# Feed-forward start-up and tile pipeline reordered: centring moved to GpSimd, first quantised-tile transpose moved into the attention tail, inner transposes split in two

A Trainium2 kernel in raw Bass, reviewed for correctness before it was run.

## The reference

~~~python
import numpy as np
import jax
import jax.numpy as jnp
def _softmax(x, axis=-1):
    return jax.nn.softmax(x, axis=axis)
def _gelu(x):
    return jax.nn.gelu(x, approximate=True)
def _silu(x):
    return jax.nn.silu(x)
def _sigmoid(x):
    return jax.nn.sigmoid(x)
def _layernorm(x, axis=-1, eps=1e-05):
    m = jnp.mean(x, axis=axis, keepdims=True)
    v = jnp.var(x, axis=axis, keepdims=True)
    return (x - m) / jnp.sqrt(v + eps)
def _scatter_add(tgt, idx, src, axis=0):
    return tgt.at[idx].add(src)
def _segment_sum(src, seg, n):
    return jax.ops.segment_sum(src, seg, n)
kernel_name = 'mk_seq_preln_d1_jaxref_r8_09df77'
def setup_inputs(seed: int=0):
    np.random.seed(seed)
    _w = jnp.asarray
    def _L0_attn_setup():
        import jax, jax.numpy as jnp
        import numpy as np
        HIDDEN = 512
        HEADS = 32
        D_K = HIDDEN // HEADS
        key = jax.random.key(seed)
        ks = jax.random.split(key, 5)
        scale = 1.0 / np.sqrt(HIDDEN)
        x = jax.random.normal(ks[0], (2, 256, HIDDEN), dtype=jnp.float32)
        w_q = jax.random.uniform(ks[1], (HIDDEN, HIDDEN), jnp.float32, -scale, scale)
        w_k = jax.random.uniform(ks[2], (HIDDEN, HIDDEN), jnp.float32, -scale, scale)
        w_v = jax.random.uniform(ks[3], (HIDDEN, HIDDEN), jnp.float32, -scale, scale)
        w_o = jax.random.uniform(ks[4], (HIDDEN, HIDDEN), jnp.float32, -scale, scale)
        return {'x': x, 'w_q': w_q, 'w_k': w_k, 'w_v': w_v, 'w_o': w_o}
    _L0_attn_in = _L0_attn_setup()
    def _L0_ffn_setup():
        import jax, jax.numpy as jnp
        import numpy as np
        import math
        SQRT7 = math.sqrt(7.0)
        EPS = 1e-05
        def int4_quant(x):
            beta = jnp.mean(jnp.abs(x), axis=-1, keepdims=True)
            x_q = jnp.clip(jnp.round(x * SQRT7 / (beta + EPS)), -8, 7)
            return x_q * (beta * SQRT7) / SQRT7
        def int8_quant(x):
            gamma = jnp.max(jnp.abs(x), axis=-1, keepdims=True)
            x_q = jnp.clip(jnp.round(x * 127.0 / (gamma + EPS)), -128, 127)
            return x_q * gamma / 127.0
        def bitlinear(x, w, scale):
            w_mean = jnp.mean(jnp.abs(w))
            w_q = jnp.clip(jnp.round(w / (w_mean + EPS)), -1.0, 1.0)
            w_eff = w_q * w_mean * scale
            return jnp.einsum('...i,oi->...o', x, w_eff)
        key = jax.random.key(seed)
        ks = jax.random.split(key, 4)
        H, I = (512, 1376)
        B, S = (2, 256)
        x = jax.random.normal(ks[0], (B, S, H), dtype=jnp.float32)
        w_gate = jax.random.uniform(ks[1], (I, H), jnp.float32, -1.0, 1.0) / np.sqrt(H)
        w_up = jax.random.uniform(ks[2], (I, H), jnp.float32, -1.0, 1.0) / np.sqrt(H)
        w_down = jax.random.uniform(ks[3], (H, I), jnp.float32, -1.0, 1.0) / np.sqrt(I)
        ones = jnp.ones((1,), jnp.float32)
        return {'x': x, 'w_gate': w_gate, 'w_up': w_up, 'w_down': w_down, 's_gate': ones, 's_up': ones, 's_down': ones}
    _L0_ffn_in = _L0_ffn_setup()
    _d = {'L0_attn_x': _L0_attn_in['x'], 'L0_attn_w_q': _L0_attn_in['w_q'], 'L0_attn_w_k': _L0_attn_in['w_k'], 'L0_attn_w_v': _L0_attn_in['w_v'], 'L0_attn_w_o': _L0_attn_in['w_o'], 'L0_ffn_w_gate': _L0_ffn_in['w_gate'], 'L0_ffn_w_up': _L0_ffn_in['w_up'], 'L0_ffn_w_down': _L0_ffn_in['w_down'], 'L0_ffn_s_gate': _L0_ffn_in['s_gate'], 'L0_ffn_s_up': _L0_ffn_in['s_up'], 'L0_ffn_s_down': _L0_ffn_in['s_down']}
    _x0 = _d['L0_attn_x']
    _d['L0_attn_x'] = jax.random.normal(jax.random.fold_in(jax.random.key(seed), 1), (2, 1024, 512), dtype=_x0.dtype)
    del _x0
    return _d
def reference(L0_attn_x, L0_attn_w_q, L0_attn_w_k, L0_attn_w_v, L0_attn_w_o, L0_ffn_w_gate, L0_ffn_w_up, L0_ffn_w_down, L0_ffn_s_gate, L0_ffn_s_up, L0_ffn_s_down):
    def _L0_attn_ref(x, w_q, w_k, w_v, w_o):
        import jax, jax.numpy as jnp
        import numpy as np
        HIDDEN = 512
        HEADS = 32
        D_K = HIDDEN // HEADS
        B, S, _ = x.shape
        def proj(w):
            y = jnp.einsum('bsd,ed->bse', x, w)
            return y.reshape(B, S, HEADS, D_K).transpose(0, 2, 1, 3)
        q, k, v = (proj(w_q), proj(w_k), proj(w_v))
        scores = jnp.einsum('bhqd,bhkd->bhqk', q, k) / jnp.sqrt(jnp.float32(D_K))
        attn = jax.nn.softmax(scores, axis=-1)
        out = jnp.einsum('bhqk,bhkd->bhqd', attn, v)
        out = out.transpose(0, 2, 1, 3).reshape(B, S, HIDDEN)
        return jnp.einsum('bse,oe->bso', out, w_o)
    def _L0_ffn_ref(x, w_gate, w_up, w_down, s_gate, s_up, s_down):
        import jax, jax.numpy as jnp
        import numpy as np
        import math
        SQRT7 = math.sqrt(7.0)
        EPS = 1e-05
        def int4_quant(x):
            beta = jnp.mean(jnp.abs(x), axis=-1, keepdims=True)
            x_q = jnp.clip(jnp.round(x * SQRT7 / (beta + EPS)), -8, 7)
            return x_q * (beta * SQRT7) / SQRT7
        def int8_quant(x):
            gamma = jnp.max(jnp.abs(x), axis=-1, keepdims=True)
            x_q = jnp.clip(jnp.round(x * 127.0 / (gamma + EPS)), -128, 127)
            return x_q * gamma / 127.0
        def bitlinear(x, w, scale):
            w_mean = jnp.mean(jnp.abs(w))
            w_q = jnp.clip(jnp.round(w / (w_mean + EPS)), -1.0, 1.0)
            w_eff = w_q * w_mean * scale
            return jnp.einsum('...i,oi->...o', x, w_eff)
        xq = int4_quant(x)
        gate = bitlinear(xq, w_gate, s_gate)
        up = bitlinear(xq, w_up, s_up)
        gate = jnp.square(jax.nn.relu(gate))
        inter = int8_quant(up * gate)
        return bitlinear(inter, w_down, s_down)
    x = L0_attn_x
    x = x + _L0_attn_ref(_layernorm(x, axis=-1), L0_attn_w_q, L0_attn_w_k, L0_attn_w_v, L0_attn_w_o)
    x = x + _L0_ffn_ref(_layernorm(x, axis=-1), L0_ffn_w_gate, L0_ffn_w_up, L0_ffn_w_down, L0_ffn_s_gate, L0_ffn_s_up, L0_ffn_s_down)
    return x
_drawn_inputs = setup_inputs
def setup_inputs(seed=0):
    import zlib
    import numpy as np
    out = dict(_drawn_inputs(seed))
    spreads = {}
    factors = {}
    for name, (base, spread) in spreads.items():
        noise = np.random.default_rng([zlib.crc32(name.encode()), seed]).standard_normal(out[name].shape)
        drawn = base * np.exp(spread * noise) if base else spread * noise
        out[name] = jnp.asarray(drawn.astype(out[name].dtype))
    for name, factor in factors.items():
        out[name] = (out[name] * factor).astype(out[name].dtype)
    return out
~~~

## The kernel before

This version passed the check below.

Parts that the change does not touch are left out, as marked.

~~~python
from contextlib import ExitStack
import numpy as np
import concourse.bass as bass
from concourse import mybir
ALU = mybir.AluOpType
ACT = mybir.ActivationFunctionType
AX = mybir.AxisListType
F32 = mybir.dt.float32
BF16 = mybir.dt.bfloat16
FP16 = mybir.dt.float16
I32 = mybir.dt.int32
I16 = mybir.dt.int16
P = 128
BATCH, SEQ, HID = 2, 1024, 512
HEADS, DK = 32, 16
INTER = 1376
LN_EPS = 1e-5
Q_EPS = 1e-5
SQRT7 = float(np.sqrt(7.0))
MAGIC = 12582912.0
INT_BIAS = 16384.0
MAGIC16 = MAGIC + INT_BIAS
TOK = BATCH * SEQ
TILES = TOK // P
BT = SEQ // P
KT = HID // P
SH = P // DK
SUPERS = BATCH * HEADS // SH
SPB = HEADS // SH
GH = 4
HALF = 512
KEYT = SEQ // P
STEPS = 4 * KEYT
EARLY_TRANSPOSES = {4: 8, 5: 10, 6: 12, 7: 14}
AHEAD = 16
SIDE = 64
PAIRS = SH // 2
ROWS = 3 * DK
AUG = ROWS + 2
AUX_HIGH, AUX_LOW = 32768.0, 8.0
HALF_RANGE = 32768.0
EXPONENT = 0x7F800000
IT = (INTER + P - 1) // P
ILAST = INTER - (IT - 1) * P
MEAN_BANK = 7
LATE = 1
ROWS_AT = 1
UNIT_TILES = 4 * KEYT + 1
PIECES = 16
WEIGHT_LOADS = (None, 13, 20)
WEIGHT_SUMS = (None, 14, 21)
WEIGHT_MEANS = (None, 17, 24)
WEIGHT_ROUNDS = (None, 17, 24)
WEIGHT_SIGNS = (None, 18, 25)
WO_SUMS, WO_TOTAL, WO_ROOT, WO_SCALES, WO_PARTS = 3, 4, 5, 6, 7
NORM_TOTAL, NORM_PSUM, NORM_SUM, NORM_ROOT, NORM_OWN, NORM_POWER, NORM_SCALE, NORM_PRODUCT, NORM_BACK = range(1, 10)
TINY = 1e-30
JOBS = 4 * SUPERS
UNITS = 4 * SUPERS
UNIT_ITEMS = 32
SUP_ITEMS = 4 * UNIT_ITEMS
JOBS_AHEAD = 6
S_BANKS, T_BANK, T_BANKS, AV_BANK, JOB_BANK = 3, 3, 3, 6, 7
X_SCALE = 1024.0
W_SCALE = 16.0
CHAIN = (1, 0, 2)
NORM_BANK = (7, 6, 3)
CHUNKS = ((0, 512), (512, 512), (1024, INTER - 1024))
NCH = len(CHUNKS)
WCOL = KT * INTER
DCOL = IT * HID
XRING = 8
TAIL = 16
def build(nc, x, wqT, wkT, wvT, woT, wgT, wuT, wdT, s_gate, s_up, s_down, out):
    ctx = ExitStack()
    with ctx:
        def sb(name, shape, dt):
            return ctx.enter_context(nc.sbuf_tensor(name, shape, dt))
        def sem(name):
            return ctx.enter_context(nc.semaphore(name))
        parts_d = nc.dram_tensor("parts_d", [SUPERS, 2, SH, 2, DK, SEQ], FP16, kind="Internal").ap()
        att_d = nc.dram_tensor("att_d", [BATCH, 2 * DK, SH, SPB, SEQ], F32, kind="Internal").ap()
        rden_d = nc.dram_tensor("rden_d", [BATCH, SH, SPB, SEQ], F32, kind="Internal").ap()
        XV = sb("XV", [P, 4, 4096], F32)
        QK = sb("QK", [P, 2, PAIRS, 2, SEQ], FP16)
        PB = sb("PB", [P, 3, GH, HALF], F32)
# ... lines 87 to 91 left out
        OS = sb("OS", [P, 2, HALF], F32)
# ... lines 93 to 133 left out
        bq = sb("bq", [P, 2, 3], F32)
        agu = sb("agu", [P, 2, 3], F32)
        hmx = sb("hmx", [P, 2, 4], F32)
        hm = sb("hm", [P, 2, 4], F32)
        fbag = sb("fbag", [P, TILES, 2], F32)
        frstd = sb("frstd", [P, TILES], F32)
        def xin(t):
            if t < 4:
                return PB[:, 0, t]
            if t < BT:
                return XV[:, 3, (t - 4) * HID:(t - 3) * HID]
            return XV[:, 2, (t - BT) * HID:(t - BT + 1) * HID]
        xnr = PB[:, 1]
        tern = [tg[:, :, :].rearrange("p k n -> p (k n)"), tu[:, :, :].rearrange("p k n -> p (k n)"),
                td[:, :, :].rearrange("p k n -> p (k n)")]
        QUARTERS = (INTER, INTER, DCOL // 4)
        DQ = DCOL // 4
# ... lines 151 to 170 left out
        junk = XV[:, 0, 2560:3072]
        def wo_part(part, g):
            if g == 0:
                return spl[:, part, 2, :]
# ... lines 175 to 191 left out
        ps = ctx.enter_context(nc.psum_tensor("ps", [P, 8, 512], F32))
# ... lines 193 to 219 left out
        num_in = [sem(f"num_in{b}") for b in range(2)]
        rdn_in = [sem(f"rdn_in{b}") for b in range(2)]
        den_rec, rden_out = sem("den_rec"), sem("rden_out")
        xr_in = [sem(f"xr_in{r}") for r in range(XRING)]
        att_ready, o_psum, x2_ready, f_stats = sem("att_ready"), sem("o_psum"), sem("x2_ready"), sem("f_stats")
        f_bn, f_var, f_rs, xh_ready, x_abs = sem("f_bn"), sem("f_var"), sem("f_rs"), sem("xh_ready"), sem("x_abs")
        q_step, xq_ready, xq_psum, xq_copy = sem("q_step"), sem("xq_ready"), sem("xq_psum"), sem("xq_copy")
        g_psum, u_psum, rel_ready, sq_ready = sem("g_psum"), sem("u_psum"), sem("rel_ready"), sem("sq_ready")
        h_ready, hm_step, hs_ready, y_ready = sem("h_ready"), sem("hm_step"), sem("hs_ready"), sem("y_ready")
        hmx_ready, hw_ready, agu_ready, gu_step, magic_set = (sem("hmx_ready"), sem("hw_ready"), sem("agu_ready"),
                                                              sem("gu_step"), sem("magic_set"))
        qt_psum, qt_copy, d_psum, o_ready = sem("qt_psum"), sem("qt_copy"), sem("d_psum"), sem("o_ready")
        out_done = [sem(f"out_done{r}") for r in range(4)]
# ... lines 233 to 277 left out
        PRODUCTS = ((0, 0), (0, 1), (1, 0))
# ... lines 279 to 295 left out
        def pe_mean(pe, w):
            pe.wait_ge(w_tot, w + 1)
            if w > 0:
                pe.wait_ge(job_copy, min(JOBS, WEIGHT_MEANS[w] + JOBS_AHEAD))
            nc.tensor.matmul(ps[:, mean_bank(w), 8 * w:8 * w + 1], ones[:], wtot[:, w:w + 1], start=True, stop=True)\
                .then_inc(w_psum, 1)
# ... lines 302 to 405 left out
        def pe_superunit(pe, sup, last):
# ... lines 407 to 514 left out
                    score(3)
                    tile(3)
                    values()
                if last and step >= TAIL:
                    pe_attention_out(pe, (step - TAIL) // 2, range(step % 2 * 6, step % 2 * 6 + 6))
            if last:
                for step in range(STEPS - LATE, STEPS):
                    pe_av(pe, sup, step)
        def out_bank(t):
            return t % 2 if t < BT else 0
        OUT_PIECES = 3 * SPB
        def pe_attention_out(pe, t, pieces=range(OUT_PIECES)):
            for m in pieces:
                g, (a, b) = m // 3, PRODUCTS[m % 3]
                if m == 0:
                    pe.wait_ge(att_ready, t + 1)
                    if t == 0:
                        pe.wait_ge(wo_low, SPB)
                        pe.wait_ge(s_used, SUP_ITEMS * SUPERS)
                    elif t < BT:
                        pe.wait_ge(x2_ready, max(1, t - 1))
                    else:
                        pe.wait_ge(x2_ready, t)
                last = nc.tensor.matmul(ps[:, out_bank(t), :], attp[:, t % 2, a, g, :], wo_part(b, g),
                                        start=(m == 0), stop=(m == OUT_PIECES - 1))
                if m == OUT_PIECES - 1:
                    last.then_inc(o_psum, 1)
        def pe_xq_transpose(pe, t):
            pe.wait_ge(xq_ready, t + 1)
            if t >= 2:
                pe.wait_ge(qt_copy, (t - 1) * 2)
            dst = ps[:, 1, :].bitcast(BF16)
            for k in range(KT):
                last = nc.tensor.transpose(dst[:, k * P:(k + 1) * P], xh16[:, t % 2, k * P:(k + 1) * P], identb[:])
            last.then_inc(xq_psum, 1)
        def pe_gate_up(pe, t, c):
            if c == 0:
                pe.wait_ge(xq_copy, t + 1)
            n, (at, width) = t * NCH + c, CHUNKS[c]
            for w, bank, done, used in ((tg, 2, g_psum, rel_ready), (tu, 4, u_psum, h_ready)):
                if n >= 2:
                    pe.wait_ge(used, n - 1)
                for k in range(KT):
                    last = nc.tensor.matmul(ps[:, bank + n % 2, 0:width], xqT[:, t % 2, k, :],
                                            w[:, k, at:at + width], start=(k == 0), stop=(k == KT - 1))
                last.then_inc(done, 1)
        def pe_inner_transpose(pe, t):
            pe.wait_ge(y_ready, t + 1)
            if t >= 1:
                pe.wait_ge(qt_copy, t * 2)
            for k in (8, 9, 10, 0, 1, 2, 3, 4, 5, 6, 7):
                n = P if k < IT - 1 else ILAST
                dst = ps[:, 6, :].bitcast(BF16)[0:n, k * P:(k + 1) * P] if k < 8 else \
                    ps[:, 1, :].bitcast(BF16)[0:n, (k - 4) * P:(k - 3) * P]
                last = nc.tensor.transpose(dst, hin16[:, t % 2, k * P:k * P + n], identb[:])
                if k in (10, 7):
                    last.then_inc(qt_psum, 1)
        def pe_down(pe, t):
            pe.wait_ge(qt_copy, t * 2 + 2)
            if t >= 1:
                pe.wait_ge(o_ready, t)
            for k in range(IT):
                n = P if k < IT - 1 else ILAST
                last = nc.tensor.matmul(ps[:, 7, :], qiT[0:n, t % 2, k, :], td[0:n, k, :],
                                        start=(k == 0), stop=(k == IT - 1))
            last.then_inc(d_psum, 1)
        def tile_at(t):
            return 0 <= t < TILES
        @block.tensor
        def _(pe):
# ... lines 585 to 594 left out
            for n in range(JOBS_AHEAD):
                for m in range(3 * KT):
                    pe_job(pe, n, m)
                if n == 0:
                    pe.wait_ge(xt_copy, BT)
                    pe.wait_ge(xl_ready, BT)
                    pe_norm(pe, 2)
                if n == 3:
                    pe.wait_ge(s_in, 48)
                    nc.tensor.matmul(ps[:, 4, 0:3], ones[0:1, :], srow[:], start=True, stop=True).then_inc(s_psum3, 1)
            pe.wait_ge(ident_ok, 3)
            item = 0
# ... lines 607 to 618 left out
                        if item == 44:
                            pe_max_rows(pe, 0)
                if t == 9:
                    pe_mean(pe, 0)
            for sup in range(SUPERS):
                pe_superunit(pe, sup, sup == SUPERS - 1)
            pe.wait_ge(os_copy, UNITS)
            pe.wait_ge(s_used, SUP_ITEMS * SUPERS)
            pe.wait_ge(rows_used, UNITS)
            pe.wait_ge(x2_ready, BT)
            for w in range(3):
                pe.wait_ge(w_tern[w], PIECES if w else 4)
            pe.wait_ge(w_fac, 3)
            pe_xq_transpose(pe, 0)
            for p in range(TILES + 1):
                if tile_at(p):
                    pe_gate_up(pe, p, 0)
                    pe_gate_up(pe, p, 1)
                if tile_at(p - 1):
                    pe_inner_transpose(pe, p - 1)
                if tile_at(p):
                    pe_gate_up(pe, p, 2)
                if tile_at(p + 1):
                    pe_xq_transpose(pe, p + 1)
                if p + 2 >= BT and tile_at(p + 2):
                    pe_attention_out(pe, p + 2)
                if tile_at(p - 1):
                    pe_down(pe, p - 1)
        def act_tile_copy(act, t):
            b = t // BT
# ... lines 649 to 674 left out
        def act_abs(act, w, m):
            half = m // (PIECES // 2)
            if m % (PIECES // 2) == 0:
                act.wait_ge(raw_in[w][half], 48 if (w, half) == (2, 1) else 32)
                if m == 0:
                    act.wait_ge(w_low, 5)
# ... lines 681 to 688 left out
        def act_ternary_gate(act, q):
            act.wait_ge(magic_set, 2)
            act.wait_ge(w_round[0], q + 1)
            nc.scalar.activation(ternq(0, q), raw(0, q), ACT.Sign, bias=magic_neg[:]).then_inc(w_tern[0], 1)
        def act_ternary(act, w, m):
            act.wait_ge(w_round[w], m // 4 + 1)
            nc.scalar.activation(piece(ternq, w, m), piece(raw, w, m), ACT.Sign, bias=magic_neg[:]).then_inc(w_tern[w], 1)
        def act_out_weight_squares(act, g):
            act.wait_ge(wo_in, 64)
# ... lines 698 to 722 left out
        def act_sums(act, at):
            act.wait_ge(av_done, KEYT * (at + 1))
            act.wait_ge(os_out[at % 2], 16 * (at // 2 + 1))
            nc.scalar.activation(OS[:, at % 2, :], ps[:, AV_BANK, :], ACT.Copy).then_inc(os_copy, 1)
        def act_rows(act, at):
            act.wait_ge(rows_psum, at + 1)
            act.wait_ge(nm_in[at % 2], 32 * (at // 2 + 1))
            nc.scalar.activation(nmT[:, at % 2, :], ps[0:2 * GH, rows_bank(at), :].bitcast(FP16)[:, 0:HALF],
                                 ACT.Copy).then_inc(rows_used, 1)
        def act_superunit(act, sup, last):
            for step in range(STEPS):
# ... lines 734 to 742 left out
                act_exp(act, sup, step, 3)
                if r == 1 and at + 1 < UNITS:
                    act_rows(act, at + 1)
                if last and step in (22, 24):
                    act_abs_x(act, (step - 22) // 2)
            if last:
                act_sums(act, UNITS - 1)
        def act_abs_x(act, t):
            act.wait_ge(xh_ready, t + 1)
            if t >= 4:
                act.wait_ge(xq_ready, t - 3)
            if t >= 1:
                act.wait_ge(x_abs, t)
            nc.scalar.activation(junk, xh[:, t % 2, :], ACT.Abs, scale=1.0 / HID,
                                 accum_out=bsum[:, t % 4:t % 4 + 1]).then_inc(x_abs, 1)
        def act_xq_copy(act, t):
            act.wait_ge(xq_psum, t + 1)
            if t >= 2:
                act.wait_ge(u_psum, (t - 1) * NCH)
            nc.scalar.activation(xqT[:, t % 2].rearrange("p k t -> p (k t)"), ps[:, 1, :].bitcast(I16)[:, 0:HID],
                                 ACT.Copy, bias=-INT_BIAS).then_inc(xq_copy, 1)
        def act_gate(act, t, c):
            n, width = t * NCH + c, CHUNKS[c][1]
            act.wait_ge(g_psum, n + 1)
            if n >= 2:
                act.wait_ge(h_ready, n - 1)
# ... lines 769 to 772 left out
        def act_inner_round(act, t):
            act.wait_ge(hs_ready, t + 1)
            nc.scalar.activation(hin[:, t % 2, :], hin[:, t % 2, :], ACT.Identity, bias=magic16[:],
                                 scale=hm[:, t % 2, 2:3]).then_inc(y_ready, 1)
        def act_inner_copy(act, t):
            act.wait_ge(qt_psum, t * 2 + 1)
            if t >= 2:
                act.wait_ge(d_psum, t - 1)
            src = ps[:, 1, :].bitcast(I16)
            nc.scalar.activation(qiT[:, t % 2, 8:10, :].rearrange("p k t -> p (k t)"), src[:, 4 * P:6 * P],
                                 ACT.Copy, bias=-INT_BIAS)
            nc.scalar.activation(qiT[0:ILAST, t % 2, 10, :], src[0:ILAST, 6 * P:7 * P],
                                 ACT.Copy, bias=-INT_BIAS).then_inc(qt_copy, 1)
            act.wait_ge(qt_psum, t * 2 + 2)
            nc.scalar.activation(qiT[:, t % 2, 0:8, :].rearrange("p k t -> p (k t)"), ps[:, 6, :].bitcast(I16),
                                 ACT.Copy, bias=-INT_BIAS).then_inc(qt_copy, 1)
        @block.scalar
        def _(act):
            act_squares(act, 1)
            act_tile_copy(act, 0)
            act_tile_copy(act, 1)
# ... lines 794 to 824 left out
            act.wait_ge(w_tern[0], 4)
            act.reg_load(exp_reg, expscale[0:1, 2:3].bitcast(I32))
            for sup in range(SUPERS):
                act_superunit(act, sup, sup == SUPERS - 1)
            for w in range(3):
                act.wait_ge(w_tern[w], PIECES if w else 4)
            act_xq_copy(act, 0)
            for p in range(TILES):
                act_gate(act, p, 0)
                act_gate(act, p, 1)
                if tile_at(p - 1):
                    act_inner_copy(act, p - 1)
                act_gate(act, p, 2)
                if tile_at(p + 1):
                    act_xq_copy(act, p + 1)
                act_inner_round(act, p)
                if tile_at(p + 2):
                    act_abs_x(act, p + 2)
            act_inner_copy(act, TILES - 1)
        def dve_bn(dve, t):
            dve.wait_ge(x_in[t], 16)
            if t >= 4:
                dve.wait_ge(stats, t // 4)
            nc.vector.bn_stats(bst[:, t % 4, :], xin(t)).then_inc(bn_step, 1)
        def dve_stats(dve, j):
            dve.wait_ge(bn_step, j * 4 + 4)
# ... lines 851 to 855 left out
        def dve_normalise(dve, t):
# ... lines 857 to 861 left out
            nc.vector.tensor_scalar(xnr[:, t % 4, :], xin(t), bag[:, t % 4, 0:1], rstd[:, t % 4:t % 4 + 1],
                                    ALU.subtract, ALU.mult).then_inc(xn_ready, 1)
        def dve_tiles(dve, j):
            for r in range(4):
# ... lines 866 to 869 left out
        def dve_total(dve, w):
            dve.wait_ge(w_abs, 4 + PIECES * w)
            nc.vector.reduce_sum(wtot[:, w:w + 1], wsum[:, w, 0:PIECES if w else 4], AX.X).then_inc(w_tot, 1)
        def dve_out_weight_total(dve):
            dve.wait_ge(wo_sq, SPB)
            nc.vector.reduce_sum(wosum[:, 0:1], wosq[:, :], AX.X).then_inc(wo_norm, 1)
        def dve_out_weight_sum(dve):
            dve.wait_ge(wo_norm, NORM_PSUM)
            nc.vector.tensor_scalar(wosum[:, 1:2], ps[:, JOB_BANK, 32:33], TINY, None, ALU.add).then_inc(wo_norm, 1)
        def dve_out_weight_scales(dve):
            own = woscale[:, 0:1]
            dve.wait_ge(wo_norm, NORM_ROOT)
            nc.vector.tensor_scalar(own, woroot[:], HALF_RANGE / float(np.sqrt(HID)), None, ALU.mult).then_inc(wo_norm, 1)
            dve.wait_ge(wo_norm, NORM_OWN)
            nc.vector.tensor_scalar(own.bitcast(I32), own.bitcast(I32), EXPONENT, None, ALU.bitwise_and).then_inc(wo_norm, 1)
            dve.wait_ge(wo_norm, NORM_POWER)
            nc.vector.tensor_scalar(woscale[:, 1:2], own, W_SCALE, None, ALU.mult).then_inc(wo_norm, 1)
            dve.wait_ge(wo_norm, NORM_SCALE)
            nc.vector.tensor_tensor(woscale[:, 2:3], woscale[:, 1:2], qkscale[:, 2:3], ALU.mult).then_inc(wo_norm, 1)
            dve.wait_ge(wo_norm, NORM_PRODUCT)
            nc.vector.reciprocal(woscale[:, 3:4], woscale[:, 2:3]).then_inc(wo_norm, 1)
        def dve_factor(dve, w):
# ... lines 892 to 894 left out
            dve.wait_ge(w_step, 3 * w + 1)
            nc.vector.tensor_scalar(wrec[:, w:w + 1], wmean[:, w:w + 1], Q_EPS, None, ALU.add).then_inc(w_step, 1)
            nc.vector.tensor_tensor(wfac[:, w:w + 1], scal[:, w:w + 1], wmean[:, w:w + 1], ALU.mult)\
                .then_inc(w_step, 1)
            dve.wait_ge(w_step, 3 * w + 3)
            nc.vector.reciprocal(wrec[:, w:w + 1], wrec[:, w:w + 1]).then_inc(w_fac, 1)
        def dve_total_squares(dve, w):
            c = CHAIN.index(w)
            dve.wait_ge(wn_psum, c + 1)
            nc.vector.tensor_scalar(sqtot[:, w:w + 1], ps[:, NORM_BANK[w], w:w + 1], 1e-30, None, ALU.max).then_inc(wn_tot, 1)
        def dve_scales(dve, w):
            c = CHAIN.index(w)
# ... lines 907 to 910 left out
            dve.wait_ge(wn_step, 2 * c + 1)
            nc.vector.tensor_scalar(own.bitcast(I32), own.bitcast(I32), EXPONENT, None, ALU.bitwise_and).then_inc(wn_step, 1)
            dve.wait_ge(wn_step, 2 * c + 2)
            nc.vector.tensor_scalar(wscale[:, w:w + 1], own, W_SCALE, None, ALU.mult).then_inc(wn_scale, 1)
        def dve_exp_scale(dve):
            nc.vector.tensor_tensor(expscale[:, 0:1], qkscale[:, 0:1], qkscale[:, 1:2], ALU.mult).then_inc(wn_step, 1)
# ... lines 917 to 921 left out
        def dve_v_back(dve):
            dve.wait_ge(wn_scale, 3)
            nc.vector.tensor_scalar(vback[:, 0:1], wscale[:, 2:3], X_SCALE, None, ALU.mult).then_inc(wn_step, 1)
            dve.wait_ge(wn_step, 9)
            nc.vector.reciprocal(vback[:, 1:2], vback[:, 0:1]).then_inc(v_back, 1)
        def dve_weights(dve, w, c, n, order):
            dve.wait_ge(w_high, order)
            nc.vector.scalar_tensor_tensor(out=wpart[w][:, 1, :, c:c + n], in0=wraw[w][:, :, c:c + n], scalar=wscale[:, w:w + 1],
                                           in1=wpart[w][:, 0, :, c:c + n], op0=ALU.mult, op1=ALU.subtract).then_inc(w_low, 1)
        def dve_tile_rest(dve, t):
            dve.wait_ge(xt_copy, t + 1)
            high = xparts[t // BT][:, 0, :, t % BT * P:(t % BT + 1) * P]
            nc.vector.scalar_tensor_tensor(out=xparts[t // BT][:, 1, :, t % BT * P:(t % BT + 1) * P],
                                           in0=ps[:, tile_bank(t), :].rearrange("p (k t) -> p k t", k=KT), scalar=X_SCALE,
                                           in1=high, op0=ALU.mult, op1=ALU.subtract).then_inc(xl_ready, 1)
        def dve_max(dve, sup, unit, k):
            qt, p, side, kh = item_of(k)
# ... lines 939 to 942 left out
            if k == 0 and v >= 2:
                dve.wait_ge(nm_ready, v - 1)
            nc.vector.tensor_reduce(mx[:, v % 2, idx, kh:kh + 1], ps[:, at % S_BANKS, :], AX.X, ALU.max).then_inc(s_used, 1)
            if k == UNIT_ITEMS - 1:
                dve.wait_ge(s_used, at + 1)
                if v >= 2:
                    dve.wait_ge(nm_parts, v - 1)
# ... lines 950 to 971 left out
        def dve_tail(dve):
            nc.vector.tensor_scalar(wfd[:], wfac[:, 2:3], 1.0 / 127.0, None, ALU.mult).then_inc(scal_ok, 1)
            dve.wait_ge(scal_ok, 2)
            nc.vector.tensor_copy(gu[:, 0:2], wfac[:, 0:2]).then_inc(gu_step, 1)
            nc.vector.tensor_scalar(gu[:, 2:3], wfac[:, 1:2], -1.0, None, ALU.mult).then_inc(gu_step, 1)
            dve.wait_ge(gu_step, 2)
            nc.vector.tensor_tensor(gu[:, 2:3], gu[:, 2:3], wfac[:, 1:2], ALU.max).then_inc(gu_step, 1)
            dve.wait_ge(gu_step, 3)
            for t in range(BT):
                dve_x2(dve, t)
                if t == 1:
                    for w in range(3):
                        dve.wait_ge(w_tern[w], PIECES if w else 4)
                    dve_centre(dve, 0)
                    dve_centre(dve, 1)
                if t in (4, 5):
                    dve_quant(dve, t - 4)
        def dve_reciprocal(dve, b):
            dve.wait_ge(den_in[b], 16)
            nc.vector.reciprocal(den[:, b, :], den[:, b, :]).then_inc(den_inv, 1)
            dve.wait_ge(den_inv, b + 1)
            nc.vector.tensor_scalar(den[:, b, :], den[:, b, :], qkscale[:, 2:3], None, ALU.mult).then_inc(den_rec, 1)
        def dve_x2(dve, t):
            r, xs = t % 4, xr[:, t % XRING, :]
            dve.wait_ge(o_psum, t + 1)
            dve.wait_ge(xr_in[t % XRING], t // XRING * 16 + 16)
            if t == 0:
                dve.wait_ge(wo_norm, NORM_BACK)
            nc.vector.scalar_tensor_tensor(out=xs, in0=ps[:, out_bank(t), :], scalar=woscale[:, 3:4], in1=xs,
                                           op0=ALU.mult, op1=ALU.add).then_inc(x2_ready, 1)
            dve.wait_ge(x2_ready, t + 1)
            nc.vector.bn_stats(bst[:, r, :], xs).then_inc(f_bn, 1)
            dve.wait_ge(f_bn, t + 1)
            nc.vector.bn_aggr(fbag[:, t, :], bst[:, r, :]).then_inc(f_stats, 1)
        def dve_centre(dve, t):
            dve.wait_ge(f_stats, t + 1)
            if t >= 2:
                dve.wait_ge(xq_psum, t - 1)
            nc.vector.tensor_scalar(xh[:, t % 2, :], xr[:, t % XRING, :], fbag[:, t, 0:1], None, ALU.subtract).then_inc(xh_ready, 1)
        def dve_quant(dve, t):
            s, r, n = t % 2, t % 4, 4 * t
            mean = bsum[:, r:r + 1]
            dve.wait_ge(x_abs, t + 1)
            dve.wait_ge(f_rs, t + 1)
            nc.vector.tensor_scalar(bq[:, s, 0:1], mean, frstd[:, t:t + 1], Q_EPS, ALU.mult, ALU.add).then_inc(q_step, 1)
            if t >= 2:
                dve.wait_ge(hs_ready, t - 1)
# ... lines 1019 to 1025 left out
            dve.wait_ge(q_step, n + 3)
            nc.vector.tensor_scalar(xh[:, s, :], xh[:, s, :], bq[:, s, 2:3], MAGIC16, ALU.mult, ALU.add).then_inc(q_step, 1)
            dve.wait_ge(q_step, n + 4)
            nc.vector.tensor_scalar(xh[:, s, :], xh[:, s, :], MAGIC16 + 7.0, MAGIC16 - 8.0, ALU.min, ALU.max)\
                .then_inc(xq_ready, 1)
        def dve_inner(dve, t, c):
            n, (at, width) = t * NCH + c, CHUNKS[c]
# ... lines 1033 to 1035 left out
            if c == 0 and t >= 2:
                dve.wait_ge(qt_psum, (t - 1) * 2)
            nc.vector.tensor_tensor(chunk, ps[:, 4 + n % 2, 0:width], rel[:, n % 2, 0:width], ALU.mult).then_inc(h_ready, 1)
            dve.wait_ge(h_ready, n + 1)
            nc.vector.tensor_reduce(hmx[:, t % 2, c:c + 1], chunk, AX.X, ALU.max, apply_absolute_value=True)\
                .then_inc(hmx_ready, 1)
        def dve_inner_scale(dve, t):
# ... lines 1043 to 1045 left out
            if t >= 2:
                dve.wait_ge(o_ready, t - 1)
                dve.wait_ge(y_ready, t - 1)
            nc.vector.tensor_reduce(top, hmx[:, s, 0:NCH], AX.X, ALU.max).then_inc(hm_step, 1)
            dve.wait_ge(hm_step, n + 1)
            nc.vector.tensor_scalar(h[:, 0:1], top, agu[:, s, 2:3], Q_EPS, ALU.mult, ALU.add).then_inc(hm_step, 1)
            nc.vector.tensor_scalar(h[:, 3:4], top, agu[:, s, 2:3], wfd[:, 0:1], ALU.mult, ALU.mult).then_inc(hw_ready, 1)
            dve.wait_ge(hm_step, n + 2)
# ... lines 1054 to 1056 left out
        def dve_out(dve, t):
# ... lines 1058 to 1061 left out
            nc.vector.scalar_tensor_tensor(out=outt[:, t % 2, :], in0=ps[:, 7, :], scalar=hm[:, t % 2, 3:4],
                                           in1=xr[:, t % XRING, :], op0=ALU.mult, op1=ALU.add).then_inc(o_ready, 1)
        def xr_count(t, r):
            return (t - r) * 4 + 16
        @block.vector
        def _(dve):
# ... lines 1068 to 1130 left out
            for p in range(TILES + 2):
# ... lines 1132 to 1135 left out
                if p == 2:
                    dve_reciprocal(dve, 1)
                if tile_at(p):
                    for c in range(NCH):
                        dve_inner(dve, p, c)
                    dve_inner_scale(dve, p)
                if tile_at(p + 2):
                    if p + 2 >= BT:
                        dve_x2(dve, p + 2)
                    dve_centre(dve, p + 2)
        def cast(out_, in_):
            return nc.gpsimd.tensor_scalar(out_, in_, 1.0, 0.0, ALU.mult, ALU.add)
        def pool_split_job(pool, n):
            s = n % 2
            own_wait(pool, job_copy, n + 1)
            if n >= 2:
                own_wait(pool, parts_out[s], 32 * (n // 2))
            cast(spl[:, s, 0, :], qk32[:, s, :]).then_inc(spl_step, 1)
            own_wait(pool, spl_step, n + 1)
            nc.gpsimd.tensor_tensor(spl[:, s, 1, :], qk32[:, s, :], spl[:, s, 0, :], ALU.subtract).then_inc(job_split, 1)
        def pool_split_max(pool, sup, unit):
            s = unit % 2
# ... lines 1158 to 1164 left out
            low = nmb[:, :, :, 1, :].rearrange("p q s h -> p (q s) h")
            nc.gpsimd.tensor_scalar(high, v, 1.0 / AUX_HIGH, 0.0, ALU.mult, ALU.add).then_inc(nm_step, 1)
            own_wait(pool, nm_step, n + 1)
            nc.gpsimd.tensor_scalar(w, high, AUX_HIGH, 0.0, ALU.mult, ALU.add).then_inc(nm_step, 1)
            own_wait(pool, nm_step, n + 2)
            nc.gpsimd.tensor_tensor(w, v, w, ALU.subtract).then_inc(nm_step, 1)
            own_wait(pool, nm_step, n + 3)
            nc.gpsimd.tensor_scalar(low, w, 1.0 / AUX_LOW, 0.0, ALU.mult, ALU.add).then_inc(nm_parts, 1)
        def pool_values(pool, sup, set_, batch, group):
            if isinstance(batch, int):
# ... lines 1175 to 1178 left out
            src = src[:, :, bass.ds(group * P + set_ * 64, 64)].rearrange("p k (h d) -> p k h d", h=GH)
            nc.gpsimd.tensor_copy(Vg[:, set_, :, :, 0:DK], src).then_inc(vg_ready, 1)
        def pool_out_weight_root(pool):
            own_wait(pool, wo_norm, NORM_SUM)
            nc.gpsimd.tensor_tensor(woroot[:], wosum[:, 1:2], expo[:, 0:1], ALU.pow).then_inc(wo_norm, 1)
        def pool_out_weight_parts(pool, g):
            own_wait(pool, wo_norm, NORM_SCALE)
            if g > 0:
                own_wait(pool, wo_low, g)
            nc.gpsimd.tensor_scalar(wo[:, g, :], wo[:, g, :], woscale[:, 1:2], 0.0, ALU.mult, ALU.add).then_inc(wo_split, 1)
            own_wait(pool, wo_split, 2 * g + 1)
            cast(wo_part(0, g), wo[:, g, :]).then_inc(wo_split, 1)
            own_wait(pool, wo_split, 2 * g + 2)
            nc.gpsimd.tensor_tensor(wo_part(1, g), wo[:, g, :], wo_part(0, g), ALU.subtract).then_inc(wo_low, 1)
        def pool_round(pool, w, q):
            if q == 0:
                own_wait(pool, w_fac, w + 1)
            own_wait(pool, w_abs, 4 + PIECES * w)
            nc.gpsimd.tensor_scalar(raw(w, q), raw(w, q), wrec[:, w:w + 1], MAGIC, ALU.mult, ALU.add).then_inc(w_round[w], 1)
        def pool_superunit(pool, sup, batch, group, nbatch, ngroup, last):
            for step in range(0, STEPS, KEYT):
# ... lines 1200 to 1221 left out
                if at == WEIGHT_SIGNS[1] + 3:
                    own_wait(pool, w_tern[1], PIECES)
                    own_wait(pool, job_split, job_in(at - 1) + 1)
                    nc.gpsimd.memset(XV[ILAST:P, 3, 2 * DQ - HID:2 * DQ], 0.0).then_inc(down_zero, 1)
                    pool.wait_ge(down_zero, 1)
        def pool_att(pool, t):
            b, at = t // BT, t % BT * P
            if t == 0:
                pool.wait_ge(num_in[0], 16)
                pool.wait_ge(rdn_in[0], 64)
                for w in range(3):
                    pool.wait_ge(w_tern[w], PIECES if w else 4)
            if t == BT:
                pool.wait_ge(num_in[1], 16)
# ... lines 1236 to 1244 left out
            own_wait(pool, att_split, 2 * t + 2)
            nc.gpsimd.tensor_tensor(attp[:, t % 2, 1, :, :], att32[:, :, :], attp[:, t % 2, 0, :, :], ALU.subtract)\
                .then_inc(att_ready, 1)
        def pool_rstd(pool, t):
            r = t % 4
            own_wait(pool, f_stats, t + 1)
            nc.gpsimd.tensor_scalar(vpe[:, r:r + 1], fbag[:, t, 1:2], LN_EPS, 1.0, ALU.add, ALU.mult).then_inc(f_var, 1)
            own_wait(pool, f_var, t + 1)
            nc.gpsimd.tensor_tensor(frstd[:, t:t + 1], vpe[:, r:r + 1], expo[:, r:r + 1], ALU.pow).then_inc(f_rs, 1)
        @block.gpsimd
        def _(pool):
            g = nc.gpsimd
            g.memset(expo[:], -0.5).then_inc(consts, 1)
            g.memset(ident[:], 0.0).then_inc(id_zero, 1)
            pool.wait_ge(id_zero, 1)
            g.affine_select(out=ident[:], in_=ident[:], compare_op=ALU.not_equal, fill=1.0, base=0,
                            pattern=[[-1, P]], channel_multiplier=1).then_inc(ident_ok, 1)
            g.memset(ones[:], 1.0).then_inc(consts, 1)
            g.memset(magic[:], MAGIC).then_inc(consts, 1)
            g.memset(magic16[:], MAGIC16).then_inc(magic_set, 1)
            g.memset(magic_neg[:], -MAGIC).then_inc(magic_set, 1)
            pool.wait_ge(consts, 1)
            def rstds(j):
                own_wait(pool, stats, j + 1)
                if not first(j, 1):
                    own_wait(pool, xn_ready, j * 4)
                g.tensor_scalar(vpe[:], bag[:, :, 1], LN_EPS, 1.0, ALU.add, ALU.mult).then_inc(var_ok, 1)
                own_wait(pool, var_ok, j + 1)
                g.tensor_tensor(rstd[:], vpe[:], expo[:], ALU.pow).then_inc(rs_ready, 1)
# ... lines 1274 to 1297 left out
            own_wait(pool, vg_ones, 1)
            own_wait(pool, v_copy, BT)
            pool_values(pool, 0, 0, 0, 0)
            own_wait(pool, vg_ready, 1)
            pool_split_max(pool, 0, 0)
            for q in range(4):
                pool_round(pool, 0, q)
            own_wait(pool, v_copy, TILES)
            for sup in range(SUPERS):
                pool_superunit(pool, sup, sup // SPB, sup % SPB, (sup + 1) // SPB, (sup + 1) % SPB, sup == SUPERS - 1)
            for t in range(TILES):
                pool_rstd(pool, t)
                if t + 2 < TILES:
                    pool_att(pool, t + 2)
        def sp_parts_out(sp, n):
            sup, qk, half = job_of(n)
            sp.wait_ge(job_split, n + 1)
            for part in range(2):
                dst = parts_d[sup, qk, :, part, :, half * HALF:(half + 1) * HALF]
                sp.dma_start(dst, spl[:, n % 2, part, :]).then_inc(parts_out[n % 2], 16)
        def sp_stack(sp, sup, qk, start, n, landed):
            heads = parts_d[sup, qk].rearrange("(p s) a d t -> s (a d) p t", s=2)
# ... lines 1320 to 1350 left out
        def sp_sums_out(sp, at):
            unit, batch, group = at % 4, at // 4 // SPB, at // 4 % SPB
            gl, half = unit // 2, unit % 2
            dst = att_d[batch, :, gl * GH:(gl + 1) * GH, group, half * HALF:(half + 1) * HALF]
            sp.wait_ge(os_copy, at + 1)
            sp.dma_start(dst.rearrange("x h t -> h x t"), OS[:, at % 2, :]).then_inc(os_out[at % 2], 16)
        def sp_superunit(sp, sup, last):
            for unit in range(4):
# ... lines 1359 to 1370 left out
                if last:
                    if unit == 0:
                        sp_rden_out(sp, 0)
                        sp.wait_ge(st_psum, (SUPERS - 1) * 4 * STEPS)
                        sp_rdn_in(sp, 0)
                if at == 1:
# ... lines 1377 to 1496 left out
_WEIGHTS = {"wqT": "L0_attn_w_q", "wkT": "L0_attn_w_k", "wvT": "L0_attn_w_v", "woT": "L0_attn_w_o",
            "wgT": "L0_ffn_w_gate", "wuT": "L0_ffn_w_up", "wdT": "L0_ffn_w_down"}
_SCALES = {"s_gate": "L0_ffn_s_gate", "s_up": "L0_ffn_s_up", "s_down": "L0_ffn_s_down"}
def kernel(**inputs):
# ... lines 1501 to 1509 left out
    args = {name: nc.dram_tensor(name, a.shape, mybir.dt.from_np(a.dtype), kind="ExternalInput").ap()
            for name, a in arrays.items()}
    out = nc.dram_tensor("out", (TOK, HID), F32, kind="ExternalOutput").ap()
# ... lines 1513 to 1516 left out
~~~

## The change

The change shortens the passage from attention to the feed-forward part and tightens its per-tile pipeline. Tile 0 is transposed into PSUM bank 2 before the last value matmuls and copied to `xqT` before `act_sums`, so the gate and up matmuls can start at once. Centring moves from VectorE to GpSimd as `x * 1 + (-mean)`, with a new `fneg` column and `f_neg` semaphore. The inner transposes become two parts, bank 6 first and bank 1 later, so that ScalarE copies overlap TensorE work and the down projection can start on the first eight blocks.

~~~diff
--- before.py
+++ after.py
@@ -136,8 +136,9 @@
         hmx = sb("hmx", [P, 2, 4], F32)
         hm = sb("hm", [P, 2, 4], F32)
         fbag = sb("fbag", [P, TILES, 2], F32)
         frstd = sb("frstd", [P, TILES], F32)
+        fneg = sb("fneg", [P, TILES], F32)
         def xin(t):
             if t < 4:
                 return PB[:, 0, t]
             if t < BT:
@@ -222,8 +223,9 @@
         den_rec, rden_out = sem("den_rec"), sem("rden_out")
         xr_in = [sem(f"xr_in{r}") for r in range(XRING)]
         att_ready, o_psum, x2_ready, f_stats = sem("att_ready"), sem("o_psum"), sem("x2_ready"), sem("f_stats")
         f_bn, f_var, f_rs, xh_ready, x_abs = sem("f_bn"), sem("f_var"), sem("f_rs"), sem("xh_ready"), sem("x_abs")
+        f_neg = sem("f_neg")
         q_step, xq_ready, xq_psum, xq_copy = sem("q_step"), sem("xq_ready"), sem("xq_psum"), sem("xq_copy")
         g_psum, u_psum, rel_ready, sq_ready = sem("g_psum"), sem("u_psum"), sem("rel_ready"), sem("sq_ready")
         h_ready, hm_step, hs_ready, y_ready = sem("h_ready"), sem("hm_step"), sem("hs_ready"), sem("y_ready")
         hmx_ready, hw_ready, agu_ready, gu_step, magic_set = (sem("hmx_ready"), sem("hw_ready"), sem("agu_ready"),
@@ -517,8 +519,9 @@
                     values()
                 if last and step >= TAIL:
                     pe_attention_out(pe, (step - TAIL) // 2, range(step % 2 * 6, step % 2 * 6 + 6))
             if last:
+                pe_xq_transpose(pe, 0)
                 for step in range(STEPS - LATE, STEPS):
                     pe_av(pe, sup, step)
         def out_bank(t):
             return t % 2 if t < BT else 0
@@ -538,13 +541,19 @@
                 last = nc.tensor.matmul(ps[:, out_bank(t), :], attp[:, t % 2, a, g, :], wo_part(b, g),
                                         start=(m == 0), stop=(m == OUT_PIECES - 1))
                 if m == OUT_PIECES - 1:
                     last.then_inc(o_psum, 1)
+        def xq_bank(t):
+            return 1 if t else 2
         def pe_xq_transpose(pe, t):
             pe.wait_ge(xq_ready, t + 1)
-            if t >= 2:
-                pe.wait_ge(qt_copy, (t - 1) * 2)
-            dst = ps[:, 1, :].bitcast(BF16)
+            if t == 0:
+                pe.wait_ge(s_used, SUP_ITEMS * SUPERS)
+            elif t == 1:
+                pe.wait_ge(x2_ready, BT)
+            elif t >= 3:
+                pe.wait_ge(qt_copy, (t - 2) * 2)
+            dst = ps[:, xq_bank(t), :].bitcast(BF16)
             for k in range(KT):
                 last = nc.tensor.transpose(dst[:, k * P:(k + 1) * P], xh16[:, t % 2, k * P:(k + 1) * P], identb[:])
             last.then_inc(xq_psum, 1)
         def pe_gate_up(pe, t, c):
@@ -557,24 +566,32 @@
                 for k in range(KT):
                     last = nc.tensor.matmul(ps[:, bank + n % 2, 0:width], xqT[:, t % 2, k, :],
                                             w[:, k, at:at + width], start=(k == 0), stop=(k == KT - 1))
                 last.then_inc(done, 1)
-        def pe_inner_transpose(pe, t):
-            pe.wait_ge(y_ready, t + 1)
-            if t >= 1:
-                pe.wait_ge(qt_copy, t * 2)
-            for k in (8, 9, 10, 0, 1, 2, 3, 4, 5, 6, 7):
+        def pe_inner_transpose(pe, t, part):
+            if part == 0:
+                pe.wait_ge(y_ready, t + 1)
+                if t == 0:
+                    pe.wait_ge(os_copy, UNITS)
+                else:
+                    pe.wait_ge(qt_copy, t * 2 - 1)
+            else:
+                pe.wait_ge(xq_copy, min(t + 3, TILES))
+                if t >= 1:
+                    pe.wait_ge(qt_copy, t * 2)
+            for k in (range(8), range(8, IT))[part]:
                 n = P if k < IT - 1 else ILAST
-                dst = ps[:, 6, :].bitcast(BF16)[0:n, k * P:(k + 1) * P] if k < 8 else \
+                dst = ps[:, 6, :].bitcast(BF16)[0:n, k * P:(k + 1) * P] if part == 0 else \
                     ps[:, 1, :].bitcast(BF16)[0:n, (k - 4) * P:(k - 3) * P]
                 last = nc.tensor.transpose(dst, hin16[:, t % 2, k * P:k * P + n], identb[:])
-                if k in (10, 7):
-                    last.then_inc(qt_psum, 1)
+            last.then_inc(qt_psum, 1)
         def pe_down(pe, t):
-            pe.wait_ge(qt_copy, t * 2 + 2)
+            pe.wait_ge(qt_copy, t * 2 + 1)
             if t >= 1:
                 pe.wait_ge(o_ready, t)
             for k in range(IT):
+                if k == 8:
+                    pe.wait_ge(qt_copy, t * 2 + 2)
                 n = P if k < IT - 1 else ILAST
                 last = nc.tensor.matmul(ps[:, 7, :], qiT[0:n, t % 2, k, :], td[0:n, k, :],
                                         start=(k == 0), stop=(k == IT - 1))
             last.then_inc(d_psum, 1)
@@ -621,26 +638,24 @@
                 if t == 9:
                     pe_mean(pe, 0)
             for sup in range(SUPERS):
                 pe_superunit(pe, sup, sup == SUPERS - 1)
-            pe.wait_ge(os_copy, UNITS)
-            pe.wait_ge(s_used, SUP_ITEMS * SUPERS)
             pe.wait_ge(rows_used, UNITS)
-            pe.wait_ge(x2_ready, BT)
             for w in range(3):
                 pe.wait_ge(w_tern[w], PIECES if w else 4)
             pe.wait_ge(w_fac, 3)
-            pe_xq_transpose(pe, 0)
             for p in range(TILES + 1):
                 if tile_at(p):
                     pe_gate_up(pe, p, 0)
                     pe_gate_up(pe, p, 1)
                 if tile_at(p - 1):
-                    pe_inner_transpose(pe, p - 1)
+                    pe_inner_transpose(pe, p - 1, 0)
+                if tile_at(p + 1):
+                    pe_xq_transpose(pe, p + 1)
                 if tile_at(p):
                     pe_gate_up(pe, p, 2)
-                if tile_at(p + 1):
-                    pe_xq_transpose(pe, p + 1)
+                if tile_at(p - 1):
+                    pe_inner_transpose(pe, p - 1, 1)
                 if p + 2 >= BT and tile_at(p + 2):
                     pe_attention_out(pe, p + 2)
                 if tile_at(p - 1):
                     pe_down(pe, p - 1)
@@ -745,8 +760,9 @@
                     act_rows(act, at + 1)
                 if last and step in (22, 24):
                     act_abs_x(act, (step - 22) // 2)
             if last:
+                act_xq_copy(act, 0)
                 act_sums(act, UNITS - 1)
         def act_abs_x(act, t):
             act.wait_ge(xh_ready, t + 1)
             if t >= 4:
@@ -758,9 +774,9 @@
         def act_xq_copy(act, t):
             act.wait_ge(xq_psum, t + 1)
             if t >= 2:
                 act.wait_ge(u_psum, (t - 1) * NCH)
-            nc.scalar.activation(xqT[:, t % 2].rearrange("p k t -> p (k t)"), ps[:, 1, :].bitcast(I16)[:, 0:HID],
+            nc.scalar.activation(xqT[:, t % 2].rearrange("p k t -> p (k t)"), ps[:, xq_bank(t), :].bitcast(I16)[:, 0:HID],
                                  ACT.Copy, bias=-INT_BIAS).then_inc(xq_copy, 1)
         def act_gate(act, t, c):
             n, width = t * NCH + c, CHUNKS[c][1]
             act.wait_ge(g_psum, n + 1)
@@ -777,15 +793,16 @@
         def act_inner_copy(act, t):
             act.wait_ge(qt_psum, t * 2 + 1)
             if t >= 2:
                 act.wait_ge(d_psum, t - 1)
+            nc.scalar.activation(qiT[:, t % 2, 0:8, :].rearrange("p k t -> p (k t)"), ps[:, 6, :].bitcast(I16),
+                                 ACT.Copy, bias=-INT_BIAS).then_inc(qt_copy, 1)
+        def act_inner_rest(act, t):
+            act.wait_ge(qt_psum, t * 2 + 2)
             src = ps[:, 1, :].bitcast(I16)
             nc.scalar.activation(qiT[:, t % 2, 8:10, :].rearrange("p k t -> p (k t)"), src[:, 4 * P:6 * P],
                                  ACT.Copy, bias=-INT_BIAS)
             nc.scalar.activation(qiT[0:ILAST, t % 2, 10, :], src[0:ILAST, 6 * P:7 * P],
-                                 ACT.Copy, bias=-INT_BIAS).then_inc(qt_copy, 1)
-            act.wait_ge(qt_psum, t * 2 + 2)
-            nc.scalar.activation(qiT[:, t % 2, 0:8, :].rearrange("p k t -> p (k t)"), ps[:, 6, :].bitcast(I16),
                                  ACT.Copy, bias=-INT_BIAS).then_inc(qt_copy, 1)
         @block.scalar
         def _(act):
             act_squares(act, 1)
@@ -827,21 +844,23 @@
             for sup in range(SUPERS):
                 act_superunit(act, sup, sup == SUPERS - 1)
             for w in range(3):
                 act.wait_ge(w_tern[w], PIECES if w else 4)
-            act_xq_copy(act, 0)
             for p in range(TILES):
                 act_gate(act, p, 0)
                 act_gate(act, p, 1)
                 if tile_at(p - 1):
                     act_inner_copy(act, p - 1)
-                act_gate(act, p, 2)
                 if tile_at(p + 1):
                     act_xq_copy(act, p + 1)
+                act_gate(act, p, 2)
+                if tile_at(p - 1):
+                    act_inner_rest(act, p - 1)
                 act_inner_round(act, p)
                 if tile_at(p + 2):
                     act_abs_x(act, p + 2)
             act_inner_copy(act, TILES - 1)
+            act_inner_rest(act, TILES - 1)
         def dve_bn(dve, t):
             dve.wait_ge(x_in[t], 16)
             if t >= 4:
                 dve.wait_ge(stats, t // 4)
@@ -981,10 +1000,8 @@
                 dve_x2(dve, t)
                 if t == 1:
                     for w in range(3):
                         dve.wait_ge(w_tern[w], PIECES if w else 4)
-                    dve_centre(dve, 0)
-                    dve_centre(dve, 1)
                 if t in (4, 5):
                     dve_quant(dve, t - 4)
         def dve_reciprocal(dve, b):
             dve.wait_ge(den_in[b], 16)
@@ -1002,13 +1019,8 @@
             dve.wait_ge(x2_ready, t + 1)
             nc.vector.bn_stats(bst[:, r, :], xs).then_inc(f_bn, 1)
             dve.wait_ge(f_bn, t + 1)
             nc.vector.bn_aggr(fbag[:, t, :], bst[:, r, :]).then_inc(f_stats, 1)
-        def dve_centre(dve, t):
-            dve.wait_ge(f_stats, t + 1)
-            if t >= 2:
-                dve.wait_ge(xq_psum, t - 1)
-            nc.vector.tensor_scalar(xh[:, t % 2, :], xr[:, t % XRING, :], fbag[:, t, 0:1], None, ALU.subtract).then_inc(xh_ready, 1)
         def dve_quant(dve, t):
             s, r, n = t % 2, t % 4, 4 * t
             mean = bsum[:, r:r + 1]
             dve.wait_ge(x_abs, t + 1)
@@ -1138,12 +1150,10 @@
                 if tile_at(p):
                     for c in range(NCH):
                         dve_inner(dve, p, c)
                     dve_inner_scale(dve, p)
-                if tile_at(p + 2):
-                    if p + 2 >= BT:
-                        dve_x2(dve, p + 2)
-                    dve_centre(dve, p + 2)
+                if p + 2 >= BT and tile_at(p + 2):
+                    dve_x2(dve, p + 2)
         def cast(out_, in_):
             return nc.gpsimd.tensor_scalar(out_, in_, 1.0, 0.0, ALU.mult, ALU.add)
         def pool_split_job(pool, n):
             s = n % 2
@@ -1247,11 +1257,18 @@
                 .then_inc(att_ready, 1)
         def pool_rstd(pool, t):
             r = t % 4
             own_wait(pool, f_stats, t + 1)
+            nc.gpsimd.tensor_scalar(fneg[:, t:t + 1], fbag[:, t, 0:1], -1.0, 0.0, ALU.mult, ALU.add).then_inc(f_neg, 1)
             nc.gpsimd.tensor_scalar(vpe[:, r:r + 1], fbag[:, t, 1:2], LN_EPS, 1.0, ALU.add, ALU.mult).then_inc(f_var, 1)
             own_wait(pool, f_var, t + 1)
             nc.gpsimd.tensor_tensor(frstd[:, t:t + 1], vpe[:, r:r + 1], expo[:, r:r + 1], ALU.pow).then_inc(f_rs, 1)
+        def pool_centre(pool, t):
+            own_wait(pool, f_neg, t + 1)
+            if t >= 2:
+                own_wait(pool, xq_psum, t - 1)
+            nc.gpsimd.tensor_scalar(xh[:, t % 2, :], xr[:, t % XRING, :], ones[:, 0:1], fneg[:, t:t + 1], ALU.mult, ALU.add)\
+                .then_inc(xh_ready, 1)
         @block.gpsimd
         def _(pool):
             g = nc.gpsimd
             g.memset(expo[:], -0.5).then_inc(consts, 1)
@@ -1304,11 +1321,20 @@
                 pool_round(pool, 0, q)
             own_wait(pool, v_copy, TILES)
             for sup in range(SUPERS):
                 pool_superunit(pool, sup, sup // SPB, sup % SPB, (sup + 1) // SPB, (sup + 1) % SPB, sup == SUPERS - 1)
-            for t in range(TILES):
+            for t in range(BT):
                 pool_rstd(pool, t)
-                if t + 2 < TILES:
+                if t in (0, 1):
+                    pool_centre(pool, t)
+                if t + 2 < BT:
+                    pool_att(pool, t + 2)
+            for t in range(2, TILES):
+                if t >= BT:
+                    pool_rstd(pool, t)
+                pool_centre(pool, t)
+                if t >= BT - 2 and t + 2 < TILES:
+                    own_wait(pool, xq_ready, t + 1)
                     pool_att(pool, t + 2)
         def sp_parts_out(sp, n):
             sup, qk, half = job_of(n)
             sp.wait_ge(job_split, n + 1)
~~~

## The check

The check is the build for the chip, then a run in the instruction-level simulator with its race detector on. The run must end, and the outputs must be finite and agree with the reference within bounds. The ways it can end:

A. it passes
B. a data race: two accesses to the same memory (SBUF, PSUM or DRAM) that nothing orders, a PSUM bank conflict among them
C. a semaphore race: a wait that different increments can meet, or an increment or clear that is not ordered with a wait and can change what the wait sees
D. deadlock or hang: instructions wait on each other for ever, whether the build finds the cycle, the simulator stops, or the run times out
E. NaN or inf turns up in an output or on the way
F. wrong values: finite, but they differ from the reference by more than the check allows
G. a read of memory that was never written or still holds another tile's data, or an access out of bounds
H. the build refuses the kernel: no space, an operand or instruction that the hardware rules do not allow, or a check of the builder such as low-precision accumulation
I. the chip stops the program with an error

## The review, before the run

**Bank 2, tile 0.** `xq_bank(0)` is 2, a score bank. VectorE's reductions are its readers in the code shown, and `pe.wait_ge(s_used, SUP_ITEMS * SUPERS)` covers the last of 1024. ScalarE copies it out, and `pe_gate_up(0, 0)`, which rewrites bank 2, waits `xq_copy >= 1`. `rows_bank` is not shown. The last `act_rows` is at ScalarE step 17 and `act_abs_x(0)` at step 22, and the latter leads to `xq_ready`, so even a row bank of 2 would be ordered. Safe.

**Bank 1.**
- Tile 1 waits `x2_ready >= BT`, so the read of attention tile 7 is over.
- Tile 2 has no wait of its own, but `pe_gate_up(1, 0)` has already waited `xq_copy >= 2`.
- For t >= 3, `qt_copy >= (t - 2) * 2` means both copies of inner tile t-3, the last bank 1 user, are done.
- Part 1 of inner tile t follows `pe_xq_transpose(t + 2)` and waits `xq_copy >= min(t + 3, TILES)`. At t = 14 and 15 this is 16, the full count, and `qt_copy >= 2t` covers the previous part 1.

**Bank 6.** Part 0 of tile 0 waits `os_copy >= UNITS`, after the last attention sum is read. Later tiles wait `qt_copy >= 2t - 1`, exactly the first copy of tile t-1.

**Other banks.** The last `pe_av` consumes the final exponentials, so banks 3 to 5 are free before gate/up. Attention output from tile 8 uses bank 0 with `x2_ready >= t`.

**Inner counts.** TensorE raises `qt_psum` to 2t+1 then 2t+2. `act_inner_copy` and `act_inner_rest` wait those values and raise `qt_copy` to the same numbers. `pe_down` waits 2t+1, then 2t+2 at k = 8, where the second copy's blocks begin. `qiT` reuse is still held by `d_psum >= t - 1`; `hin` reuse by `qt_psum >= 2(t-1)`.

**Deadlock, start-up.** ScalarE step 22 needs GpSimd centre 0, hence x2 of tile 0, hence TensorE step 17. Step 24 likewise needs TensorE step 19. Attention tile 7 at step 30 needs `pool_att(7)`, after `pool_rstd(5)`, after x2 of tile 5, after quant 0. No edge points back. ScalarE waits for transpose 0 before `act_sums`, and TensorE issues it before the last `pe_av`.

**Deadlock, steady state.** TensorE now transposes tile p+1 before gate/up chunk 2 of tile p. This would hang if VectorE quantised p+1 after `dve_inner(p, 2)`. The quantiser's wait `hs_ready >= t - 1` and the position of the hidden lines put it ahead of `dve_inner` in iteration p. ScalarE also copies p+1 before gate chunk 2, matching TensorE. The new `own_wait(pool, xq_ready, t + 1)` needs quant t in VectorE iteration t-1, while attention tile t+2 is consumed at the end of TensorE iteration t. Centres 2 to 6 precede `pool_att(8)`, so the batch 1 loads cannot block them.

**GpSimd loops.** Rstd covers 0–7 then 8–15, centre covers 0, 1 then 2–15, and att covers 2–7 then 8–15. Each occurs once.

**`xh`, `xr`, `fneg`.** Centre t waits `xq_psum >= t - 1`, so transpose t-2 has read its `xh` slot. The `xr` read follows `f_stats` through `f_neg`. The slot's later read in `dve_out(t)` is downstream of this centre. `fneg` has one column per tile and an explicit wait. First use of `xh` is ordered after the `w_tern` waits in `pool_att(0)`. `xh_ready` has only GpSimd incrementing it now.

**Numerics and legality.** Multiplying by 1.0 and adding the negated mean equals the old subtraction in fp32. `ones` is used in matmuls with `wtot`, so both pointer scalars appear to be fp32, meeting the same-dtype rule in the Trainium skill's VectorE page. `fneg` costs 64 bytes per partition.

**Least trust.** `act_xq_copy(0)` now writes `xqT` before `act_sums`, with no wait for the last `pe_av`. The declaration of `xqT` is not shown. Had it shared bytes with the `PB` slot or the value operand that the last `pe_av` reads, the old order would have hidden that and the new one would race. The visible feed-forward scratch, `junk`, lies in `XV`, and the `w_tern` chain covers that area.

A 0.80, B 0.07, C 0.01, D 0.05, E 0.005, F 0.02, G 0.01, H 0.03, I 0.005

Forecast: A

## The result

The version passed the check. It also gave the right result on a Trainium2 chip.

## Why

The version ended with correct values, with the race detector on, and a chip run was also right. No run with a single wait removed is shown. What follows comes from reading the code, and every slip named below is not run.

**Bank 1.** From the attention output on, three kinds of user share it: the odd attention tiles up to 7, the transposes of quantised tiles 1 to 15, and part 1 of the inner transposes.
- Tile 1 waits `x2_ready` for `BT`, so VectorE has read attention tile 7.
- Tile 2 needs no wait of its own, because `pe_gate_up(1, 0)` has already waited `xq_copy >= 2` and no part 1 has run yet.
- From tile 3 the line is `pe.wait_ge(qt_copy, (t - 2) * 2)`. Inner tile t-3 raises `qt_copy` to 2(t-3)+2, which is the same number.
- In the other direction, part 1 waits `pe.wait_ge(xq_copy, min(t + 3, TILES))`. In trip p it handles t = p-1, so up to trip 14 the wait is p+2, which counts the copy of tile p+1, transposed just before. After that it is 16, all the copies.

The quantised tile fills bf16 columns 0 to 511 of the bank and part 1 fills 512 to 895. The columns are disjoint, but the Trainium skill's PSUM page says disjoint columns of one bank and quadrant still collide. Dropping the `xq_copy` wait would have let TensorE write while ScalarE reads.

**Bank 2 for tile 0.** The early transpose comes while attention tile 7 may still sit unread in bank 1, so `xq_bank` sends tile 0 to bank 2. The score reductions over the three score banks total 128 × 8 = 1024, and `s_used` is waited to that number. With bank 1 and only this wait, tile 7 could have been overwritten before its residual add. `pe_gate_up(0, 0)` rewrites bank 2 only after `xq_copy >= 1`.

**Bank 6.** The wait on `os_copy` left the main path and reappears in part 0 of inner tile 0. Later tiles wait `qt_copy` for 2t-1, which is the first copy of tile t-1. Without the tile 0 wait, the order after the last attention sum would rest on ScalarE's queue order alone, since `y_ready` is raised by an instruction that stands behind `act_sums`.

**Engine order.** In trip p TensorE issues part 0 of p-1, the transpose of p+1, gate/up chunk 2, then part 1 of p-1. ScalarE follows: `act_inner_copy`, `act_xq_copy`, `act_gate(act, p, 2)`, `act_inner_rest`.

Suppose `act_inner_rest` had been put directly behind `act_inner_copy`. On ScalarE it would then stand before `act_xq_copy(act, p + 1)`. On TensorE, part 1 stands after a wait for that same copy. ScalarE would wait for part 1 and part 1 for a copy queued behind it: a hang.

On VectorE, `dve_quant` for tiles from 2 appears in no shown line of the loop, so it lies in the lines left out ahead of `dve_inner`. That lets the transpose of p+1 precede chunk 2 of p.

**GpSimd centring.** The old centre ran on VectorE, the engine that adds the attention output into `xr`. The new one gets its order through `f_stats`, then `f_neg`. Slot reuse keeps the old condition, `own_wait(pool, xq_psum, t - 1)`. VectorE's in-place quantising follows through `xh_ready` and `x_abs`. Centres 0 and 1 come in the first loop and 2 to 15 in the second, sixteen increments in all.

**Numbers.** Negating the mean and multiplying by 1.0 are exact, so the add rounds once, as the subtraction did.

**Not settled.** Several declarations and loops are left out, among them `xqT`, `rows_bank` and the head of VectorE's loop. That nothing failed there rests on the runs. No timing is shown, so nothing here says whether the reordering gained speed.

## On a chip

The chip does not arbitrate when TensorE and ScalarE meet in one PSUM bank and quadrant: it raises an error, and the data can be wrong. This rests on the Trainium skill's PSUM page. The check counts an unordered bank conflict as a failure and reported none, and the chip run reported here gave the right result.

## The review in hindsight

The forecast was right. The deciding step was counting each moved wait against its increments in both directions, above all in bank 1: "the full count, and `qt_copy >= 2t` covers the previous part 1". The review matched ScalarE's copy of tile p+1 with TensorE's order, but it did not name the hang that a misplaced `act_inner_rest` would cause.

Two steps were stated more firmly than the visible code allows. "The last `act_rows` is at ScalarE step 17" takes `r` to be the step modulo 8, though its definition is left out. The place of the quantiser was argued partly from `hs_ready >= t - 1`. That wait only sets the earliest trip; the firmer ground is that the left-out lines of that loop all stand ahead of `dve_inner`. Neither changed the outcome.

The place marked as least trusted, `xqT` written with no wait for the last `pe_av`, could not be closed from the shown lines and was rightly left as a doubt. The runs reported no race there.

## What to carry to other kernels

When a pipeline is reordered, list every user of each PSUM bank in the new order and check that each change of user from one engine to another is covered by a wait, its own or an earlier one on the same engine, from which the end of the previous user's last access follows, in both directions. Treat two engines in disjoint columns of one bank as a conflict. When a wait is removed from a common path, find where each thing it protected is now waited for. When one engine's queue order changes, set it beside the order of the engines it exchanges semaphores with.
